# A change to a kernel

A Trainium2 kernel in Tile for eight cores. Each change is traced through the code before it is run; then its result is given, and at the end why.

## The inputs

From the reference program:

~~~python
kernel_name = 'mk_perceiver_d1_seqx_r4_670a15'
~~~

The reference program's inputs, by name, type and shape, before any split over the cores:

~~~text
x: bfloat16 [4, 256, 256]
ctx_1024: bfloat16 [4, 4096, 256]
L0_xattn_w1_w: bfloat16 [256, 256]
L0_xattn_w1_b: bfloat16 [256]
L0_xattn_w2_w: bfloat16 [256, 512]
L0_xattn_w2_b: bfloat16 [256]
L0_attn_q_w: bfloat16 [256, 256]
L0_attn_q_b: bfloat16 [256]
L0_attn_k_w: bfloat16 [256, 256]
L0_attn_k_b: bfloat16 [256]
L0_attn_v_w: bfloat16 [256, 256]
L0_attn_v_b: bfloat16 [256]
L0_attn_o_w: bfloat16 [256, 256]
L0_attn_o_b: bfloat16 [256]
L0_ffn_gate_w: bfloat16 [8, 256]
L0_ffn_wg: bfloat16 [8, 1024, 256]
L0_ffn_wu: bfloat16 [8, 1024, 256]
L0_ffn_wd: bfloat16 [8, 256, 1024]
~~~

## The kernel

This version passes the check below. Parts that the changes do not touch are left out, as marked.

~~~python
import ml_dtypes
import numpy as np
from concourse import bass, mybir
from concourse.replica_groups import get_hbm_peer
BF = mybir.dt.bfloat16
F32 = mybir.dt.float32
I32 = mybir.dt.int32
ACTF = mybir.ActivationFunctionType
OP = mybir.AluOpType
AX = mybir.AxisListType
GROUPS = [list(range(8))]
NEG = -1.0e30
CAP = 64
# ... lines 14 to 16 left out
        "x": (pair, None, None),
        "ctx_1024": (pair, "hbm", None),
    }
def kernel(tc, ins, outs):
    nc = tc.nc
    PE = nc.tensor
    V = nc.vector
    A = nc.scalar
    G = nc.gpsimd
    ident_np = np.eye(128, dtype=np.float32)
    tri_np = np.triu(np.ones((128, 128), np.float32), 1)
    iota_np = np.tile(np.arange(1, 129, dtype=np.float32)[None, :], (128, 1))
    parity = (np.arange(128) // 16) % 2
    par_np = np.stack([1 - parity, parity], axis=1).astype(np.float32)
    const_np = np.concatenate([ident_np, tri_np, iota_np, par_np], axis=1).astype(ml_dtypes.bfloat16)
    q = np.arange(128) % 64
    blk = np.arange(128) // 64
    k = np.arange(128)
    ok = (k[None, :] >= q[:, None]) & (k[None, :] <= q[:, None] + 64)
    first = ok & ((blk[:, None] == 1) | (k[None, :] >= 64))
    mask_np = np.where(np.stack([first, ok]), 0.0, NEG).astype(ml_dtypes.bfloat16)
    const_d = nc.inline_tensor(const_np, name="const_tab")
    mask_d = nc.inline_tensor(mask_np, name="mask_tab")
    with (
        tc.tile_pool(name="sb", bufs=1) as sb,
        tc.tile_pool(name="wk", bufs=2) as wk,
        tc.tile_pool(name="pT", bufs=1, space=bass.MemoryType.PSUM) as pT,
    ):
        def T(shape, dt, name):
            return sb.tile(shape, dt, name=name)
        ring = {"lo": 0, "hi": 2}
        def bank(i, name):
            return pT.tile([128, 512], F32, name=name, tag=f"b{i}")
        def ps2(name="s"):
            ring["lo"] = (ring["lo"] + 1) % 4
            return bank((ring["lo"] + 3) % 4, name)
        def ps(name="m"):
            ring["hi"] = (ring["hi"] + 1) % 4
            return bank(4 + (ring["hi"] + 3) % 4, name)
        def pt(name="t"):
            return ps(name)[:].bitcast(BF)
        wgT = T([128, 2, 1024], BF, "wgT")
        wuT = T([128, 2, 1024], BF, "wuT")
        wdT = T([128, 8, 256], BF, "wdT")
        cst = T([128, 386], BF, "cst")
        x_bf = T([128, 2, 256], BF, "x_bf")
        ctx = T([128, 16, 256], BF, "ctx")
        w1T = T([128, 2, 256], BF, "w1T")
        ctxT = T([128, 2, 2048], BF, "ctxT")
        w2T = T([128, 4, 256], BF, "w2T")
        wT = {nm: T([128, 2, 256], BF, "wT_" + nm) for nm in ("q", "k", "v", "o")}
        mask = T([128, 128], BF, "mask")
        wgn = T([128, 8, 256], BF, "wgn")
        wun = T([128, 8, 256], BF, "wun")
        wdn = T([128, 2, 1024], BF, "wdn")
        wsrc = {nm: ins[f"L0_ffn_{nm}"] for nm in ("wg", "wu", "wd")}
        xin = ins["x"][0]
        csrc = ins["ctx_1024"][0]
        cnat = csrc.rearrange("(n p) d -> p n d", p=128)
        def expert_view(nm, e):
            return wsrc[nm][bass.ds(e, 1), :, :].rearrange("a (n p) d -> p (a n) d", p=128)
        with tc.manual_schedule(engines={mybir.EngineType.SP, mybir.EngineType.Activation}):
            nc.sync.dma_start_transpose(out=w1T[:], in_=ins["L0_xattn_w1_w"][:, :])
            apid = A.partition_id()
            ahalf = apid % 2
            A.dma_start(out=x_bf[:, 1, :], in_=xin[bass.ds(128 - ahalf * 128, 128), :])
            A.dma_start(out=x_bf[:, 0, :], in_=xin[bass.ds(ahalf * 128, 128), :])
            pid = nc.sync.partition_id()
            half = pid % 2
            for i in range(2):
                nc.sync.dma_start_transpose(out=ctxT[:, :, 1024 * i : 1024 * i + 1024], in_=csrc[1024 * i : 1024 * i + 1024, :])
            for i in range(2):
                nc.sync.dma_start(out=ctx[:, 8 * i : 8 * i + 8, :], in_=cnat[:, 8 * i : 8 * i + 8, :])
            nc.sync.dma_start_transpose(out=w2T[:], in_=ins["L0_xattn_w2_w"][:, :])
            for nm in ("q", "k", "v", "o"):
                nc.sync.dma_start_transpose(out=wT[nm][:], in_=ins[f"L0_attn_{nm}_w"][:, :])
            nc.sync.dma_start(out=mask[:], in_=mask_d[bass.ds(half, 1), :, :].rearrange("a p k -> (a p) k"))
            for nm, dst in (("wg", wgn), ("wu", wun), ("wd", wdn)):
                nc.sync.dma_start(out=dst[:], in_=expert_view(nm, pid))
            A.preload_act_table_set("natural_log_exp_and_others")
# ... lines 97 to 111 stand in the diff
        ones = T([128, 128], BF, "ones")
        V.memset(ones[:], 1.0)
        one = ones[0:1, :]
        zero = T([128, 512], BF, "zero")
        V.memset(zero[:], 0.0)
        epsb = T([128, 1], F32, "epsb")
# ... lines 118 to 125 stand in the diff
            st = wk.tile([128, 6], F32, name="st" + nm)
            mv = wk.tile([128, 2], F32, name="mv" + nm)
            rs = wk.tile([128, 1], F32, name="rs" + nm)
            V.bn_stats(out=st[:], in_=src)
            V.bn_aggr(out=mv[:], in_=st[:])
            A.activation(rs[:], mv[:, 1:2], ACTF.Ln, bias=epsb[:, 0:1])
            A.activation(rs[:], rs[:], ACTF.Exp, scale=-0.5)
            return mv, rs
        def layernorm(src, dst, nm):
            mv, rs = rstd(src, nm)
            V.tensor_scalar(dst, src, mv[:, 0:1], rs[:, 0:1], OP.subtract, OP.mult)
        h1 = T([128, 2, 256], BF, "h1")
        b1c = T([128, 2], F32, "b1c")
        h1T = T([128, 2, 256], BF, "h1T")
        bfT = T([128, 2, 256], BF, "bfT")
        negm = T([128, 2, 2], F32, "negm")
        ssum = T([128, 2, 2, 2], F32, "ssum")
        negM = T([128, 2], F32, "negM")
        av = T([128, 2, 2], F32, "av")
        cv = T([128, 2, 2], F32, "cv")
        stot = T([128, 2], F32, "stot")
        rtot = T([128, 2], F32, "rtot")
        lse = T([128, 2], F32, "lse")
        zA = T([128, 130], F32, "zA")
        zB = T([128, 128], F32, "zB")
        rA = T([128, 130], F32, "rA")
        rB = T([128, 128], F32, "rB")
        zs = {1: zA[:].bitcast(BF)[:, 0:256], 0: zB[:].bitcast(BF)}
        zr = {0: rA[:].bitcast(BF)[:, 0:256], 1: rB[:].bitcast(BF)}
        units = [(1, 0), (1, 1), (0, 0), (0, 1)]
        cps, sps, pr, ptp, prT, ozp, oTt, z0 = {}, {}, {}, {}, {}, {}, {}, {}
        def s_mm(u, c):
            t, kh = units[u]
            sps[u, c] = bank(2 * (u % 2) + c, "s")
            for dc in range(2):
                k0 = 1024 * kh + 512 * c
                PE.matmul(sps[u, c][:], lhsT=bfT[:, dc, t * 128 : t * 128 + 128], rhs=ctxT[:, dc, k0 : k0 + 512], start=dc == 0, stop=dc == 1)
        cm = {}
        def s_max(u, c):
            t, kh = units[u]
            cm[u, c] = wk.tile([128, 1], F32, name=f"cm{c}")
            V.tensor_reduce(cm[u, c][:], sps[u, c][:], AX.X, OP.max, negate=True)
            if c == 1:
                V.tensor_tensor(negm[:, t, kh : kh + 1], cm[u, 0][:], cm[u, 1][:], OP.min)
        def s_exp(u, c):
            t, kh = units[u]
            pr[u, c] = wk.tile([128, 4, 128], BF, name=f"pr{c}")
            A.activation(
                pr[u, c][:].rearrange("p a b -> p (a b)"), sps[u, c][:], ACTF.Exp,
                bias=negm[:, t, kh : kh + 1], accum_out=ssum[:, t, kh, c : c + 1],
            )
        def stats_max(t):
            V.tensor_tensor(negM[:, t : t + 1], negm[:, t, 0:1], negm[:, t, 1:2], OP.min)
            A.activation(av[:, t, :], negm[:, t, :], ACTF.Exp, bias=negM[:, t : t + 1], scale=-1.0)
        def stats_sum(t):
            V.tensor_mul(ssum[:, t], av[:, t, :].unsqueeze(2).to_broadcast([128, 2, 2]), ssum[:, t])
            V.tensor_reduce(stot[:, t : t + 1], ssum[:, t].rearrange("p a b -> p (a b)"), AX.X, OP.add)
        def stats_end(t):
            A.activation(lse[:, 1 - t : 2 - t], stot[:, t : t + 1], ACTF.Ln)
            V.reciprocal(rtot[:, t : t + 1], stot[:, t : t + 1])
            V.tensor_scalar_mul(cv[:, t, :], av[:, t, :], rtot[:, t : t + 1])
            V.tensor_sub(zA[:, 129 - t : 130 - t], lse[:, 1 - t : 2 - t], negM[:, t : t + 1])
        def pt_mm(u, c):
            ptp[u, c] = bank(4 + c, "pp")[:].bitcast(BF)
            for j in range(4):
                tr(ptp[u, c][:, j * 128 : j * 128 + 128], pr[u, c][:, j, :])
        def pt_cp(u, c, op):
            prT[u, c] = wk.tile([128, 4, 128], BF, name=f"prT{c}")
            op(prT[u, c][:].rearrange("p a b -> p (a b)"), ptp[u, c][:, 0:512])
        def o_mm(u):
            t, kh = units[u]
            ozp[u] = bank(6 + u % 2, "oz")
            for dc in range(2):
# ... lines 199 to 206 stand in the diff
        def z_out(u):
            t, kh = units[u]
            if kh == 0:
                z0[t] = wk.tile([128, 256], F32, name="z0")
                A.mul(z0[t][:], ozp[u][:, 256:512], cv[:, t, 0:1])
            else:
                V.scalar_tensor_tensor(zs[t], ozp[u][:, 256:512], cv[:, t, 1:2], z0[t][:], OP.mult, OP.add)
        def send(dst, src, stream):
            with tc.collective(replica_groups=GROUPS, shared_outs=[dst[:]], sems=1, stream=stream) as cc:
                (recv,) = cc.sems
                for arm in tc.SwitchCoreId(engines=[mybir.EngineType.Pool], n=128):
                    peer = get_hbm_peer(arm.pa)
                    cc.remote_dma(
                        dst[:], src[:], remote_sem=recv, pid=peer.peer_pid,
                        routing_id=peer.peer_routing_id, dma_engine_mask=peer.peer_dma_mask,
                    )
# ... lines 223 to 230 stand in the diff
        wp = T([128, 2], F32, "wp")
        wo = T([128, 2], F32, "wo")
# ... lines 233 to 256 stand in the diff
        wgt = T([128, 8], F32, "wgt")
        wov = T([128, 8], F32, "wov")
        cntf = T([1, 1], F32, "cntf")
# ... lines 260 to 289 stand in the diff
        def make_base(t):
            basep[t] = bank(4 + t, "bs")
            PE.matmul(basep[t][:, 0:256], lhsT=one, rhs=b2r[:], start=True, stop=False)
            PE.matmul(basep[t][:, 0:256], lhsT=ident, rhs=x_bf[:, t, :], start=False, stop=False)
            for dc in range(2):
                PE.matmul(basep[t][:, 0:256], lhsT=h1T[:, dc, t * 128 : t * 128 + 128], rhs=w2T[:, dc, :], start=False, stop=False)
        DV, AC = V.tensor_copy, A.copy
# ... lines 297 to 303 stand in the diff
            hp, bp = {}, {}
            def bf_tr(t):
                hp[t] = bank(7 - t, "hp")[:].bitcast(BF)
                for dc in range(2):
                    tr(hp[t][:, dc * 128 : dc * 128 + 128], h1[:, t, dc * 128 : dc * 128 + 128])
            def bf_cp(t):
                DV(h1T[:, :, t * 128 : t * 128 + 128], hp[t][:, 0:256].rearrange("p (a b) -> p a b", a=2))
            def bf_mm(t):
                bp[t] = bank(5 - t, "bp")
                for kc in range(2):
                    for dc in range(2):
                        PE.matmul(bp[t][:, kc * 128 : kc * 128 + 128], lhsT=w1T[:, dc, kc * 128 : kc * 128 + 128], rhs=h1T[:, dc, t * 128 : t * 128 + 128], start=dc == 0, stop=dc == 1)
# ... lines 316 to 324 stand in the diff
            bf_tr(0)
            bf_out(1)
            bf_cp(0)
            s_mm(0, 0)
# ... lines 329 to 334 stand in the diff
            s_mm(1, 1)
            s_exp(0, 0)
            s_exp(0, 1)
            s_max(1, 0)
            s_max(1, 1)
            s_mm(2, 0)
            pt_mm(0, 0)
            s_mm(2, 1)
            pt_mm(0, 1)
            pt_cp(0, 0, DV)
            s_max(2, 0)
            s_exp(1, 0)
# ... lines 347 to 412 stand in the diff
            V.tensor_scalar_mul(dg[:, 0, :], ident, wp[:, 0:1])
            V.tensor_scalar_mul(dg[:, 1, :], ident, wo[:, 1:2])
            V.tensor_scalar_mul(dg[:, 2, :], ident, wp[:, 1:2])
            z_mm(3)
            PE.matmul(basep[0][:, 0:256], lhsT=dg[:, 0, :], rhs=zr[0], start=False, stop=True)
            PE.matmul(basep[1][:, 0:256], lhsT=dg[:, 1, :], rhs=zs[1], start=False, stop=False)
# ... lines 419 to 455 stand in the diff
                        for sq in range(2):
                            PE.matmul(
                                sb_[j][sq * 64 : sq * 64 + 64, (2 * c + e) * 128 : (2 * c + e) * 128 + 128],
                                lhsT=QT[32 * j : 32 * j + 32, c, e, sq * 64 : sq * 64 + 64],
# ... lines 460 to 559 stand in the diff
            V.tensor_reduce(den[:], wgt[:], AX.X, OP.add)
            V.reciprocal(den[:], den[:])
# ... lines 562 to 588 stand in the diff
                if ic == 3:
                    wtp = pt()
                    for c in range(4):
                        tr(wtp[:, c * 128 : c * 128 + 128], W0[:, c].rearrange("p e s -> p (e s)"))
                    A.copy(W0T[:].rearrange("p a b -> p (a b)"), wtp[:, 0:512])
        ys = T([128, 4, 256], BF, "ys")
        for c in range(4):
            p = ps()
            for ic in range(8):
                PE.matmul(p[:, 0:256], lhsT=hid[:, ic, 128 * c : 128 * c + 128], rhs=wdT[:, ic, :], start=ic == 0, stop=ic == 7)
            (V.tensor_copy if c % 2 == 0 else A.copy)(ys[:, c, :], p[:, 0:256])
        for k in range(2):
            part = ye[:, 2 * k : 2 * k + 2, :]
            with tc.collective(replica_groups=GROUPS, shared_outs=[part], sems=1, stream=f"ret{k}") as cc:
                (recv,) = cc.sems
                inc = cc.remote_dma_broadcast_einops(part, ys[:, 2 * k : 2 * k + 2, :], remote_sem=recv, rearrange="R (S p) c f -> S (R p) c f")
                cc.wait_inc(recv, inc, acquire=[part])
        cnt = nc.values_load(cnti[0:1, 0:1], engines=[eng.PE, eng.Activation, eng.DVE, eng.SP, eng.Pool], min_val=0, max_val=128)
        with tc.If(cnt > CAP):
            h3T2 = T([128, 2, 128], BF, "h3T2")
            acc = T([128, 256], F32, "acc")
            V.tensor_copy(acc[:], x2[:])
            p = pt()
            for dc in range(2):
                tr(p[:, dc * 128 : dc * 128 + 128], h3[:, dc * 128 : dc * 128 + 128])
            V.tensor_copy(h3T2[:].rearrange("p a b -> p (a b)"), p[:, 0:256])
            with tc.For_i(0, 8, 1) as e:
                raw = {}
                for nm, shape in (("wg", [128, 8, 256]), ("wu", [128, 8, 256]), ("wd", [128, 2, 1024])):
                    raw[nm] = wk.tile(shape, BF, name="raw_" + nm)
                    nc.sync.dma_start(out=raw[nm][:], in_=expert_view(nm, e))
                gt = wk.tile([128, 2, 1024], BF, name="ov_g")
                ut = wk.tile([128, 2, 1024], BF, name="ov_u")
                dt_ = wk.tile([128, 8, 256], BF, name="ov_d")
                for k in range(6):
                    expert_part(k, (raw["wg"], raw["wu"], raw["wd"]), (gt, ut, dt_), (V.tensor_copy, A.copy))
                hd_ = wk.tile([128, 8, 128], BF, name="ov_h")
                for ic in range(8):
                    pg, pu = ps("g"), ps("u")
                    for w, dst in ((gt, pg), (ut, pu)):
                        for hc in range(2):
                            PE.matmul(dst[:, 0:128], lhsT=w[:, hc, ic * 128 : ic * 128 + 128], rhs=h3T2[:, hc, :], start=hc == 0, stop=hc == 1)
                    sg = wk.tile([128, 128], BF, name="ov_s")
                    A.activation(sg[:], pg[:, 0:128], ACTF.Silu)
                    V.tensor_mul(hd_[:, ic, :], sg[:], pu[:, 0:128])
                p = ps()
                for ic in range(8):
                    PE.matmul(p[:, 0:256], lhsT=hd_[:, ic, :], rhs=dt_[:, ic, :], start=ic == 0, stop=ic == 7)
                V.scalar_tensor_tensor(acc[:], p[:, 0:256], wov[:, bass.ds(e, 1)], acc[:], OP.mult, OP.add)
            V.tensor_copy(x2[:], acc[:])
        p = ps()
        for c in range(4):
            PE.matmul(p[:, 0:256], lhsT=W0T[:, c, :], rhs=ye[:, c, :], start=c == 0, stop=c == 3)
# ... lines 642 to 651 stand in the diff
~~~

## The check

Each version is built for the chip and then run in the instruction-level simulator with its race detector on. The run must end, and the outputs must be finite and agree with the reference within bounds. A version can fail by a data race, a semaphore race, a deadlock, NaN or inf, wrong values, a read of memory that it has not written, or a refusal by the build. The simulator fills memory that was never written with NaN and refuses most reads of bytes that still belong to an earlier tile. Tile gives a tile its slot at its first write; tiles of one tag take their slots in the order in which the code first writes them, while other ready work may be reordered; a deadlock over slots is found when the kernel is built.

## Change 1, to the kernel above

~~~diff
--- before.py
+++ after.py
@@ -97,15 +97,17 @@
         G.dma_start(out=cst[:], in_=const_d[:, :])
         b1r = T([2, 128], BF, "b1r")
         G.dma_start(out=b1r[:], in_=ins["L0_xattn_w1_b"].rearrange("(n p) -> n p", p=128))
-        brow = T([6, 128], BF, "brow")
+        brow = T([8, 128], BF, "brow")
         b2r = T([1, 256], BF, "b2r")
         obr = T([1, 256], BF, "obr")
         gaten = T([8, 256], BF, "gaten")
+        wno = T([128, 2, 256], BF, "wno")
+        G.dma_start(out=gaten[:], in_=ins["L0_ffn_gate_w"][:, :])
+        for r, nm in ((0, "v"), (2, "q"), (4, "k"), (6, "o")):
+            G.dma_start(out=brow[r : r + 2, :], in_=ins[f"L0_attn_{nm}_b"].rearrange("(n p) -> n p", p=128))
         G.dma_start(out=b2r[:], in_=ins["L0_xattn_w2_b"].rearrange("(a n) -> a n", a=1))
-        for r, nm in ((0, "v"), (2, "q"), (4, "k")):
-            G.dma_start(out=brow[r : r + 2, :], in_=ins[f"L0_attn_{nm}_b"].rearrange("(n p) -> n p", p=128))
         G.dma_start(out=obr[:], in_=ins["L0_attn_o_b"].rearrange("(a n) -> a n", a=1))
-        G.dma_start(out=gaten[:], in_=ins["L0_ffn_gate_w"][:, :])
+        G.dma_start(out=wno[:], in_=ins["L0_attn_o_w"].rearrange("(n p) d -> p n d", p=128))
         ident = cst[:, 0:128]
         tri = cst[:, 128:256]
         iota = cst[:, 256:384]
@@ -118,8 +120,8 @@
         V.memset(epsb[:], 1e-5)
         def tr(dst, src):
             PE.transpose(dst, src, ident[0 : src.shape[0], 0 : src.shape[0]])
-        def warm(n, pool=ps2):
-            p = pool("warm")
+        def warm(n, b):
+            p = bank(b, "warm")
             for _ in range(n):
                 PE.matmul(p[:, 0:512], lhsT=zero[:, 0:128], rhs=zero[:], start=True, stop=True)
         def rstd(src, nm):
@@ -199,8 +201,8 @@
                 for j in range(8):
                     PE.matmul(ozp[u][:, dc * 128 : dc * 128 + 128], lhsT=ctx[:, 8 * kh + j, dc * 128 : dc * 128 + 128], rhs=prT[u, j // 4][:, j % 4, :], start=j == 0, stop=j == 7)
             oTt[u] = wk.tile([128, 2, 128], BF, name="oT")
-        def o_cp(u):
-            A.copy(oTt[u][:].rearrange("p a b -> p (a b)"), ozp[u][:, 0:256])
+        def o_cp(u, op):
+            op(oTt[u][:].rearrange("p a b -> p (a b)"), ozp[u][:, 0:256])
         def z_mm(u):
             for dc in range(2):
                 PE.matmul(ozp[u][:, 256:512], lhsT=oTt[u][:, dc, :], rhs=w2T[:, 2 + dc, :], start=dc == 0, stop=dc == 1)
@@ -223,8 +225,8 @@
                 cc.wait_inc(recv, 16, acquire=[dst[:]])
         gT = T([128, 2, 8], BF, "gT")
         pm = T([128, 2], F32, "pm")
-        bcol = T([128, 6], F32, "bcol")
-        bvb = T([128, 2], BF, "bvb")
+        bcol = T([128, 8], F32, "bcol")
+        bvb = T([128, 8], BF, "bvb")
         bqm = T([128, 2], F32, "bqm")
         obr2 = T([1, 256], BF, "obr2")
         cb = T([128, 2], F32, "cb")
@@ -233,24 +235,27 @@
         dg = T([128, 3, 128], BF, "dg")
         x1 = T([128, 2, 256], BF, "x1")
         h2 = T([128, 2, 256], BF, "h2")
-        h2T = T([128, 2, 192], BF, "h2T")
+        h2o = T([128, 2, 128], BF, "h2o")
+        h2p = T([128, 2, 64], BF, "h2p")
         QT = T([128, 2, 2, 128], BF, "QT")
         KT = T([128, 2, 192], BF, "KT")
         Va = T([128, 2, 16, 32], BF, "Va")
         G.memset(Va[:], 1.0)
         nm4 = [T([128, 4], BF, f"nm4_{j}") for j in range(4)]
-        Pw = T([128, 4, 4, 128], BF, "Pw")
-        PwT = T([128, 16, 128], BF, "PwT")
+        Pw = [T([128, 4, 128], BF, f"Pw{j}") for j in range(4)]
+        PwT = [T([128, 4, 128], BF, f"PwT{j}") for j in range(4)]
         rec = T([128, 16, 1], F32, "rec")
         att = T([128, 16, 16], BF, "att")
         attT = T([128, 2, 128], BF, "attT")
         x2 = T([128, 256], BF, "x2")
-        x2T = T([128, 2, 128], BF, "x2T")
+        x1T = T([128, 2, 128], BF, "x1T")
+        wog = T([128, 2, 2, 8], BF, "wog")
+        rowg = T([1, 2, 8], BF, "rowg")
         h3 = T([128, 256], BF, "h3")
         top = T([128, 8], F32, "top")
         sel = T([128, 8], BF, "sel")
         pos = T([128, 8], F32, "pos")
-        S0 = T([128, 8, CAP], BF, "S0")
+        S0 = [T([128, 4, CAP], BF, f"S0{i}") for i in range(2)]
         nv1 = T([128, 1], F32, "nv1")
         ew = T([128, 8], F32, "ew")
         den = T([128, 1], F32, "den")
@@ -260,30 +265,26 @@
         cnti = T([1, 1], I32, "cnti")
         W0 = T([128, 4, 8, 16], BF, "W0")
         W0T = T([128, 4, 128], BF, "W0T")
-        xs = T([128, 8, 2, CAP], BF, "xs")
-        xe = T([128, 8, 2, CAP], BF, "xe")
+        xs = [T([128, 8, CAP], BF, f"xs{i}") for i in range(2)]
+        xe = [T([128, 8, CAP], BF, f"xe{i}") for i in range(2)]
         ye = T([128, 4, 256], BF, "ye")
         allr = T([128, 8, 256], BF, "allr")
         gsum = T([8, 1], F32, "gsum")
         gcen = T([8, 256], BF, "gcen")
         gscr = T([8, 256], BF, "gscr")
-        def expert_piece(k, ops=None):
-            expert_part(k, (wgn, wun, wdn), (wgT, wuT, wdT), ops or (A.copy, A.copy))
-        eps = {}
-        def expert_half(k, h):
-            if h == 0:
-                eps[k] = ps2("eh")[:].bitcast(BF)
-            expert_part(k, (wgn, wun, wdn), (wgT, wuT, wdT), (A.copy, A.copy), eps[k], (h,))
-        def expert_part(k, raw, dst, ops, p=None, halves=(0, 1)):
+        def expert_piece(k, b, ops=None):
+            p = bank(b, "ep")[:].bitcast(BF)
+            expert_part(k, (wgn, wun, wdn), (wgT, wuT, wdT), ops or (A.copy, A.copy), p)
+        def expert_part(k, raw, dst, ops, p=None):
             if p is None:
                 p = pt("ep")
             src, out, m = raw[k // 2], dst[k // 2], k % 2
-            for i in [4 * h + n for h in halves for n in range(4)]:
+            for i in range(8):
                 if k < 4:
                     tr(p[:, i * 128 : i * 128 + 128], src[:, i, m * 128 : m * 128 + 128])
                 else:
                     tr(p[:, i * 128 : i * 128 + 128], src[:, i % 2, (4 * m + i // 2) * 128 : (4 * m + i // 2) * 128 + 128])
-            for h in halves:
+            for h in range(2):
                 view = out[:, m, 512 * h : 512 * h + 512] if k < 4 else out[:, 4 * m + 2 * h : 4 * m + 2 * h + 2, :].rearrange("p a b -> p (a b)")
                 ops[h](view, p[:, 512 * h : 512 * h + 512])
         basep = {}
@@ -297,7 +298,7 @@
         eng = mybir.EngineType
         with tc.manual_schedule(engines={eng.PE, eng.Activation, eng.DVE}):
             G.tensor_scalar(pm[:], cst[:, 384:386], 0.25, None, OP.mult)
-            warm(9)
+            warm(9, 0)
             ln = {t: rstd(x_bf[:, t, :], f"a{t}") for t in (1, 0)}
             for t in (1, 0):
                 V.tensor_scalar(h1[:, t, :], x_bf[:, t, :], ln[t][0][:, 0:1], ln[t][1][:, 0:1], OP.subtract, OP.mult)
@@ -316,9 +317,11 @@
             def bf_out(t):
                 for kc in range(2):
                     V.tensor_scalar(bfT[:, kc, t * 128 : t * 128 + 128], bp[t][:, kc * 128 : kc * 128 + 128], b1c[:, kc : kc + 1], 1.0 / 16.0, OP.add, OP.mult)
+            A.activation(gscr[:], gaten[:], ACTF.Copy, scale=-1.0 / 256.0, accum_out=gsum[:])
+            A.activation(gcen[:], gaten[:], ACTF.Identity, bias=gsum[:, 0:1])
             bf_tr(1)
             tr(hp[1][:, 512:514], b1r[:])
-            warm(1)
+            warm(1, 0)
             bf_cp(1)
             DV(b1c[:], hp[1][:, 512:514])
             bf_mm(1)
@@ -329,6 +332,13 @@
             s_mm(0, 1)
             s_max(0, 0)
             bf_mm(0)
+            gcp = bank(6, "gp")[:].bitcast(BF)
+            for dc in range(2):
+                tr(gcp[:, dc * 8 : 8 + dc * 8], gcen[:, dc * 128 : dc * 128 + 128])
+            tr(gcp[:, 16:24], brow[:])
+            A.copy(gT[:].rearrange("p a b -> p (a b)"), gcp[:, 0:16])
+            A.copy(bcol[:], gcp[:, 16:24])
+            A.copy(bvb[:], gcp[:, 16:24])
             s_max(0, 1)
             bf_out(0)
             s_mm(1, 0)
@@ -347,66 +357,56 @@
             s_exp(1, 1)
             pt_cp(0, 1, DV)
             s_max(2, 1)
-            o_mm(0)
             s_mm(3, 0)
             pt_mm(1, 0)
             s_mm(3, 1)
             pt_mm(1, 1)
+            o_mm(0)
             s_exp(2, 0)
             s_exp(2, 1)
             pt_cp(1, 0, DV)
             s_max(3, 0)
+            s_max(3, 1)
             pt_cp(1, 1, DV)
-            s_max(3, 1)
-            o_cp(0)
             stats_max(1)
+            o_cp(0, AC)
             stats_sum(1)
-            for buf in (rA[0:1, 0:1], rB[0:1, 0:1], xe[0:1, 0, 0, 0:1], ye[0:1, 0, 0:1], ye[0:1, 2, 0:1], allr[0:1, 0, 0:1], allr[64:65, 0, 0:1], allr[96:97, 0, 0:1]):
+            for buf in (rA[0:1, 0:1], rB[0:1, 0:1], xe[0][0:1, 0, 0:1], xe[1][0:1, 0, 0:1], ye[0:1, 0, 0:1], ye[0:1, 2, 0:1], allr[0:1, 0, 0:1], allr[64:65, 0, 0:1], allr[96:97, 0, 0:1]):
                 G.tensor_copy(buf, negm[0:1, 0, 1:2])
-            o_mm(1)
-            z_mm(0)
             pt_mm(2, 0)
             pt_mm(2, 1)
-            stats_end(1)
-            o_cp(1)
+            o_mm(1)
+            s_exp(3, 0)
+            s_exp(3, 1)
             pt_cp(2, 0, DV)
             pt_cp(2, 1, DV)
-            s_exp(3, 0)
-            s_exp(3, 1)
-            z_out(0)
-            z_mm(1)
-            stats_max(0)
-            z_out(1)
-            btp = bank(0, "bt")[:].bitcast(BF)
-            tr(btp[:, 0:6], brow[:])
-            A.copy(bcol[:], btp[:, 0:6])
-            A.copy(bvb[:], btp[:, 0:2])
-            A.activation(gscr[:], gaten[:], ACTF.Copy, scale=-1.0 / 256.0, accum_out=gsum[:])
-            G.tensor_scalar(gcen[:], gaten[:], gsum[:, 0:1], None, OP.add)
-            o_mm(2)
-            o_cp(2)
+            stats_end(1)
+            o_cp(1, DV)
+            z_mm(0)
             pt_mm(3, 0)
             pt_mm(3, 1)
+            z_mm(1)
+            z_out(0)
+            stats_max(0)
             pt_cp(3, 0, DV)
             stats_sum(0)
             pt_cp(3, 1, DV)
+            z_out(1)
             stats_end(0)
             send(rA, zA, "pairA")
+            o_mm(2)
+            o_cp(2, AC)
+            o_mm(3)
             z_mm(2)
             z_out(2)
-            o_mm(3)
             V.tensor_scalar_mul(bqm[:], pm[:], bcol[:, 3:4])
             make_base(0)
             make_base(1)
-            qwp = bank(1, "gp")[:].bitcast(BF)
-            for dc in range(2):
-                tr(qwp[:, dc * 8 : 8 + dc * 8], gcen[:, dc * 128 : dc * 128 + 128])
             for t in range(2):
                 V.tensor_sub(cb[:, t : t + 1], zA[:, 129 - t : 130 - t], rA[:, 128 + t : 129 + t])
             V.tensor_scalar_min(cb[:], cb[:], 80.0)
             A.activation(cb[:], cb[:], ACTF.Exp)
-            o_cp(3)
-            A.copy(gT[:].rearrange("p a b -> p (a b)"), qwp[:, 0:16])
+            o_cp(3, AC)
             V.tensor_scalar_add(wp[:], cb[:], 1.0)
             V.reciprocal(wp[:], wp[:])
             V.tensor_mul(wo[:], wp[:], cb[:])
@@ -419,37 +419,44 @@
             z_out(3)
             send(rB, zB, "pairB")
             V.scalar_tensor_tensor(x1[:, 0, :], zs[0], wo[:, 0:1], basep[0][:, 0:256], OP.mult, OP.add)
-            sb_ = [ps2("sw")[:] for _ in range(4)]
+            sb_ = [bank(j, "sw")[:] for j in range(4)]
             for j in range(2):
                 PE.matmul(sb_[j], lhsT=ident, rhs=mask[:].unsqueeze(1).to_broadcast([128, 4, 128]), start=True, stop=True)
             PE.matmul(basep[1][:, 0:256], lhsT=dg[:, 2, :], rhs=zr[1], start=False, stop=True)
             for j in range(2, 4):
                 PE.matmul(sb_[j], lhsT=ident, rhs=mask[:].unsqueeze(1).to_broadcast([128, 4, 128]), start=True, stop=True)
+            expert_piece(0, 6)
             ln = {0: rstd(x1[:, 0, :], "b0"), 1: rstd(basep[1][:, 0:256], "b1")}
             V.tensor_scalar(h2[:, 0, :], x1[:, 0, :], ln[0][0][:, 0:1], ln[0][1][:, 0:1], OP.subtract, OP.mult)
+            hp = bank(7, "hp")[:].bitcast(BF)
+            for dc in range(2):
+                tr(hp[:, dc * 128 : dc * 128 + 128], h2[:, 0, dc * 128 : dc * 128 + 128])
+            A.copy(h2o[:].rearrange("p a b -> p (a b)"), hp[:, 0:256])
             V.tensor_scalar(h2[:, 1, :], basep[1][:, 0:256], ln[1][0][:, 0:1], ln[1][1][:, 0:1], OP.subtract, OP.mult)
-            hp = pt()
-            for dc in range(2):
-                tr(hp[:, dc * 128 : dc * 128 + 128], h2[:, 0, dc * 128 : dc * 128 + 128])
-            V.tensor_copy(h2T[:, :, 64:192], hp[:, 0:256].rearrange("p (a b) -> p a b", a=2))
-            hp = pt()
+            hp = bank(4, "hp")[:].bitcast(BF)
             for dc in range(2):
                 tr(hp[:, dc * 128 : dc * 128 + 128], h2[:, 1, dc * 128 : dc * 128 + 128])
-            V.tensor_copy(h2T[:, :, 0:64], hp[:, 0:256].rearrange("p (a b) -> p a b", a=2)[:, :, 64:128])
-            qps = [ps("qp") for _ in range(2)]
+            V.tensor_copy(h2p[:], hp[:, 0:256].rearrange("p (a b) -> p a b", a=2)[:, :, 64:128])
+            qps = [bank(5 + c, "qp") for c in range(2)]
             for c in range(2):
                 for dc in range(2):
-                    PE.matmul(qps[c][:, 0:128], lhsT=wT["q"][:, dc, c * 128 : c * 128 + 128], rhs=h2T[:, dc, 64:192], start=dc == 0, stop=dc == 1)
-            kps = [ps("kp") for _ in range(2)]
+                    PE.matmul(qps[c][:, 0:128], lhsT=wT["q"][:, dc, c * 128 : c * 128 + 128], rhs=h2o[:, dc, :], start=dc == 0, stop=dc == 1)
+            kps = [bank(7 if c == 0 else 4, "kp") for c in range(2)]
             for c in range(2):
-                for dc in range(2):
-                    PE.matmul(kps[c][:, 0:192], lhsT=wT["k"][:, dc, c * 128 : c * 128 + 128], rhs=h2T[:, dc, :], start=dc == 0, stop=dc == 1)
+                for a, b, src in ((64, 192, h2o), (0, 64, h2p)):
+                    for dc in range(2):
+                        PE.matmul(kps[c][:, a:b], lhsT=wT["k"][:, dc, c * 128 : c * 128 + 128], rhs=src[:, dc, :], start=dc == 0, stop=dc == 1)
             for e in range(2):
                 V.tensor_scalar(QT[:, 0, e, :], qps[0][:, 0:128], bcol[:, 2:3], pm[:, e : e + 1], OP.add, OP.mult)
                 A.activation(QT[:, 1, e, :], qps[1][:, 0:128], ACTF.Identity, bias=bqm[:, e : e + 1], scale=pm[:, e : e + 1])
             V.tensor_scalar_add(KT[:, 0, :], kps[0][:, 0:192], bcol[:, 4:5])
             A.activation(KT[:, 1, :], kps[1][:, 0:192], ACTF.Identity, bias=bcol[:, 5:6])
-            expert_piece(0, (V.tensor_copy, V.tensor_copy))
+            vp = bank(5, "vp")
+            for dc in range(2):
+                PE.matmul(vp[:, 256:512], lhsT=h2o[:, dc, :], rhs=wT["v"][:, dc, :], start=dc == 0, stop=dc == 1)
+            for r0, src in ((0, h2p[:]), (64, h2o[:, :, 0:64])):
+                for dc in range(2):
+                    PE.matmul(vp[r0 : r0 + 64, 0:256], lhsT=src[:, dc, :], rhs=wT["v"][:, dc, :], start=dc == 0, stop=dc == 1)
             for j in range(4):
                 for c in range(2):
                     for e in range(2):
@@ -460,100 +467,118 @@
                                 rhs=KT[32 * j : 32 * j + 32, c, sq * 64 : sq * 64 + 128],
                                 start=False, stop=True, skip_group_check=True,
                             )
-            vp = ps("vp")
-            for sq in (1, 0):
-                for dc in range(2):
-                    PE.matmul(vp[:, sq * 256 : sq * 256 + 256], lhsT=h2T[:, dc, sq * 64 : sq * 64 + 128], rhs=wT["v"][:, dc, :], start=dc == 0, stop=dc == 1)
             for sq in range(2):
                 A.copy(Va[:, sq, :, 0:16], vp[:, sq * 256 : sq * 256 + 256].rearrange("p (h d) -> p h d", d=16))
-            wpt = {}
+            rp = bank(6, "rp")
+            for dc in range(2):
+                tr(rp[:].bitcast(BF)[:, dc * 128 : dc * 128 + 128], x1[:, 0, dc * 128 : dc * 128 + 128])
+            for dc in range(2):
+                for oc in range(2):
+                    PE.matmul(rp[:, 256 + dc * 8 : 264 + dc * 8], lhsT=wno[:, oc, dc * 128 : dc * 128 + 128], rhs=gT[:, oc, :], start=oc == 0, stop=oc == 1)
+            A.copy(x1T[:].rearrange("p a b -> p (a b)"), rp[:].bitcast(BF)[:, 0:256])
+            wogp = rp[:, 256:272].rearrange("p (a b) -> p a b", a=2)
+            A.copy(wog[:, 0], wogp)
             def w_sub(j):
                 PE.matmul(sb_[j], lhsT=ident, rhs=nm4[j][:].unsqueeze(2).to_broadcast([128, 4, 128]), start=False, stop=True, skip_group_check=True)
+            def w_max(j):
+                V.tensor_reduce(nm4[j][:], sb_[j].rearrange("p (g n) -> p g n", g=4), AX.X, OP.max, negate=True)
             def w_exp(j):
-                A.activation(Pw[:, j].rearrange("p a b -> p (a b)"), sb_[j], ACTF.Exp)
-            def w_tr(j, op):
-                p = pt("wpt")
+                A.activation(Pw[j][:].rearrange("p a b -> p (a b)"), sb_[j], ACTF.Exp)
+            def w_tr(j, b, op):
+                p = bank(b, "wpt")[:].bitcast(BF)
                 for g in range(4):
-                    tr(p[:, g * 128 : g * 128 + 128], Pw[:, j, g, :])
-                op(PwT[:, 4 * j : 4 * j + 4, :].rearrange("p a b -> p (a b)"), p[:, 0:512])
+                    tr(p[:, g * 128 : g * 128 + 128], Pw[j][:, g, :])
+                op(PwT[j][:].rearrange("p a b -> p (a b)"), p[:, 0:512])
             def w_pv(j):
                 for g in range(4):
                     hd = 8 * (g // 2) + 2 * j + g % 2
                     for sq in range(2):
-                        PE.matmul(po[sq * 64 : sq * 64 + 64, hd, 0:17], lhsT=PwT[:, 4 * j + g, sq * 64 : sq * 64 + 64], rhs=Va[:, sq, hd, 0:17], start=True, stop=True)
-            for j in range(4):
-                V.tensor_reduce(nm4[j][:], sb_[j].rearrange("p (g n) -> p g n", g=4), AX.X, OP.max, negate=True)
+                        PE.matmul(po[sq * 64 : sq * 64 + 64, hd, 0:17], lhsT=PwT[j][:, g, sq * 64 : sq * 64 + 64], rhs=Va[:, sq, hd, 0:17], start=True, stop=True)
+            w_max(0)
             w_sub(0)
+            w_exp(0)
+            w_max(1)
             w_sub(1)
-            obp = ps("obp")
+            w_exp(1)
+            obp = bank(7, "obp")
             for dc in range(2):
                 PE.matmul(obp[0:1, 0:256], lhsT=bvb[:, dc : dc + 1], rhs=wT["o"][:, dc, :], start=dc == 0, stop=dc == 1)
-            w_exp(0)
-            w_exp(1)
+            w_max(2)
+            w_tr(0, 5, V.tensor_copy)
             w_sub(2)
+            w_exp(2)
+            V.tensor_sub(wog[:, 1], wogp, wog[:, 0])
+            w_max(3)
+            w_tr(1, 6, V.tensor_copy)
             w_sub(3)
+            w_exp(3)
             V.tensor_add(obr2[:], obp[0:1, 0:256], obr[:])
-            w_tr(0, V.tensor_copy)
-            w_exp(2)
-            w_exp(3)
-            w_tr(1, V.tensor_copy)
-            expert_piece(1)
-            po = ps("pw")[:].rearrange("p (h d) -> p h d", d=32)
+            pl = bank(0, "pl")
+            for dc in range(2):
+                PE.matmul(pl[0:1, 16:24], lhsT=bvb[:, 6 + dc : 7 + dc], rhs=gT[:, dc, :], start=dc == 0, stop=False)
+            for dc in range(2):
+                for hl in range(2):
+                    PE.matmul(pl[0:1, 16:24], lhsT=bvb[:, dc : dc + 1], rhs=wog[:, hl, dc, :], start=False, stop=dc + hl == 2)
+            A.copy(rowg[:, 0], pl[0:1, 16:24])
+            V.tensor_sub(rowg[:, 1], pl[0:1, 16:24], rowg[:, 0])
+            po = bank(4, "pw")[:].rearrange("p (h d) -> p h d", d=32)
             w_pv(0)
-            w_tr(2, V.tensor_copy)
+            w_tr(2, 7, V.tensor_copy)
             w_pv(1)
-            w_tr(3, V.tensor_copy)
+            w_tr(3, 5, V.tensor_copy)
+            expert_piece(1, 1)
             w_pv(2)
             w_pv(3)
-            expert_piece(2)
-            warm(1)
+            for dc in range(2):
+                PE.matmul(pl[:, 0:8], lhsT=x1T[:, dc, :], rhs=gT[:, dc, :], start=dc == 0, stop=False)
+            for hl in range(2):
+                PE.matmul(pl[:, 0:8], lhsT=one, rhs=rowg[:, hl, :], start=False, stop=False)
+            px = bank(6, "px")
+            PE.matmul(px[:, 0:256], lhsT=ident, rhs=x1[:, 0, :], start=True, stop=False)
+            PE.matmul(px[:, 0:256], lhsT=one, rhs=obr2[:], start=False, stop=False)
+            expert_piece(2, 2)
             V.reciprocal(rec[:], po[:, :, 16:17])
             V.tensor_mul(att[:], po[:, :, 0:16], rec[:].to_broadcast([128, 16, 16]))
-            px = ps("px")
-            PE.matmul(px[:, 0:256], lhsT=ident, rhs=x1[:, 0, :], start=True, stop=False)
-            PE.matmul(px[:, 0:256], lhsT=one, rhs=obr2[:], start=False, stop=False)
-            ap_ = pt()
+            ap_ = bank(5, "ap")[:].bitcast(BF)
             for dc in range(2):
                 tr(ap_[:, dc * 128 : dc * 128 + 128], att[:].rearrange("p h d -> p (h d)")[:, dc * 128 : dc * 128 + 128])
             V.tensor_copy(attT[:].rearrange("p a b -> p (a b)"), ap_[:, 0:256])
-            expert_half(3, 0)
+            warm(1, 3)
+            for dc in range(2):
+                for hl in range(2):
+                    PE.matmul(pl[:, 0:8], lhsT=attT[:, dc, :], rhs=wog[:, hl, dc, :], start=False, stop=dc + hl == 2)
             for dc in range(2):
                 PE.matmul(px[:, 0:256], lhsT=attT[:, dc, :], rhs=wT["o"][:, dc, :], start=False, stop=dc == 1)
-            A.copy(x2[:], px[:, 0:256])
-            expert_half(3, 1)
-            ln3 = rstd(px[:, 0:256], "c")
-            xp = pt()
-            for dc in range(2):
-                tr(xp[:, dc * 128 : dc * 128 + 128], x2[:, dc * 128 : dc * 128 + 128])
-            expert_half(4, 0)
-            V.tensor_copy(x2T[:].rearrange("p a b -> p (a b)"), xp[:, 0:256])
-            pl = ps("pl")
-            warm(1)
-            for dc in range(2):
-                PE.matmul(pl[:, 0:8], lhsT=x2T[:, dc, :], rhs=gT[:, dc, :], start=dc == 0, stop=dc == 1)
-            warm(2)
-            expert_half(4, 1)
             V.max(out=top[:], in_=pl[:, 0:8])
             V.tensor_scalar(sel[:], pl[:, 0:8], top[:, 1:2], None, OP.is_ge)
-            V.tensor_scalar(h3[:], x2[:], ln3[0][:, 0:1], ln3[1][:, 0:1], OP.subtract, OP.mult)
-            pc = ps("pc")
+            A.copy(x2[:], px[:, 0:256])
+            ln3 = rstd(px[:, 0:256], "c")
+            pc = bank(4, "pc")
             PE.matmul(pc[:, 0:8], lhsT=tri, rhs=sel[:], start=True, stop=True)
-            warm(2)
+            warm(1, 3)
+            expert_piece(3, 1)
             V.scalar_tensor_tensor(pos[:], pc[:, 0:8], 1.0, sel[:], OP.add, OP.mult)
-            dp = [ps("dp") for _ in range(2)]
-            for hh in range(2):
+            dp = {(hc, hh): bank((7, 5, 2, 3)[2 * hh + hc], "dp") for hh in range(2) for hc in range(2)}
+            def slots(hh):
                 V.tensor_tensor(
-                    S0[:, 4 * hh : 4 * hh + 4, :], iota[:, 0:CAP].unsqueeze(1).to_broadcast([128, 4, CAP]),
+                    S0[hh][:], iota[:, 0:CAP].unsqueeze(1).to_broadcast([128, 4, CAP]),
                     pos[:, 4 * hh : 4 * hh + 4].unsqueeze(2).to_broadcast([128, 4, CAP]), OP.is_equal,
                 )
+            slots(0)
+            V.tensor_scalar(h3[:], x2[:], ln3[0][:, 0:1], ln3[1][:, 0:1], OP.subtract, OP.mult)
+            slots(1)
+            for hh in range(2):
                 for hc in range(2):
-                    PE.matmul(dp[hc][:, 256 * hh : 256 * hh + 256], lhsT=h3[:, hc * 128 : hc * 128 + 128], rhs=S0[:, 4 * hh : 4 * hh + 4, :].rearrange("p e s -> p (e s)"), start=True, stop=True)
-            V.tensor_copy(xs[:, :, 0, :], dp[0][:].rearrange("p (e s) -> p e s", e=8))
-            A.copy(xs[:, :, 1, :], dp[1][:].rearrange("p (e s) -> p e s", e=8))
+                    PE.matmul(dp[hc, hh][:, 0:256], lhsT=h3[:, hc * 128 : hc * 128 + 128], rhs=S0[hh][:].rearrange("p e s -> p (e s)"), start=True, stop=True)
+            for hh in range(2):
+                V.tensor_copy(xs[0][:, 4 * hh : 4 * hh + 4, :].rearrange("p e s -> p (e s)"), dp[0, hh][:, 0:256])
+                A.copy(xs[1][:, 4 * hh : 4 * hh + 4, :].rearrange("p e s -> p (e s)"), dp[1, hh][:, 0:256])
             PE.matmul(pc[0:1, 16:24], lhsT=ones[:, 0:1], rhs=sel[:], start=True, stop=True)
-            warm(1)
             V.tensor_scalar(nv1[:], top[:, 0:1], ln3[1][:, 0:1], -1.0, OP.mult, OP.mult)
             A.activation(ew[:], pl[:, 0:8], ACTF.Exp, bias=nv1[:, 0:1], scale=ln3[1][:, 0:1])
+            A.preload_act_table_set("silu_and_others")
+            expert_piece(4, 2, (V.tensor_copy, A.copy))
+            expert_piece(5, 3, (V.tensor_copy, V.tensor_copy))
             V.tensor_reduce(cntf[:], pc[0:1, 16:24], AX.X, OP.max)
             V.tensor_copy(cnti[:], cntf[:])
             V.tensor_mul(wgt[:], ew[:], sel[:])
@@ -562,27 +587,25 @@
             V.tensor_scalar_mul(wgt[:], wgt[:], den[:, 0:1])
             V.tensor_scalar(wov[:], pos[:], float(CAP), None, OP.is_gt)
             V.tensor_mul(wov[:], wov[:], wgt[:])
-            V.tensor_mul(
-                W0[:].rearrange("p c e s -> p e c s"), S0[:].rearrange("p e (c s) -> p e c s", s=16),
-                wgt[:].unsqueeze(2).unsqueeze(3).to_broadcast([128, 8, 4, 16]),
-            )
-            A.preload_act_table_set("silu_and_others")
-            expert_piece(5, (V.tensor_copy, V.tensor_copy))
-            warm(1)
-        with tc.collective(replica_groups=GROUPS, shared_outs=[xe[:]], sems=1, stream="disp") as cc:
-            (recv,) = cc.sems
-            inc = cc.remote_dma_broadcast_einops(
-                xe[:].rearrange("p r c s -> p r (c s)"), xs[:].rearrange("p e c s -> p e (c s)"),
-                remote_sem=recv, rearrange="R p S f -> S p R f",
-            )
-            cc.wait_inc(recv, inc, acquire=[xe[:]])
+            for hh in range(2):
+                V.tensor_mul(
+                    W0[:, :, 4 * hh : 4 * hh + 4, :].rearrange("p c e s -> p e c s"), S0[hh][:].rearrange("p e (c s) -> p e c s", s=16),
+                    wgt[:, 4 * hh : 4 * hh + 4].unsqueeze(2).unsqueeze(3).to_broadcast([128, 4, 4, 16]),
+                )
+            warm(1, 1)
+        for hc in range(2):
+            with tc.collective(replica_groups=GROUPS, shared_outs=[xe[hc][:]], sems=1, stream=f"disp{hc}") as cc:
+                (recv,) = cc.sems
+                inc = cc.remote_dma_broadcast_einops(xe[hc][:], xs[hc][:], remote_sem=recv, rearrange="R p S f -> S p R f")
+                cc.wait_inc(recv, inc, acquire=[xe[hc][:]])
         hid = T([128, 8, 512], BF, "hid")
         with tc.manual_schedule(engines={eng.PE, eng.Activation, eng.DVE}):
             for ic in range(8):
                 pg, pu = (ps2("g")[:], ps2("u")[:]) if ic % 2 == 0 else (ps("g")[:], ps("u")[:])
-                for w, dst in ((wgT, pg), (wuT, pu)):
-                    for hc in range(2):
-                        PE.matmul(dst, lhsT=w[:, hc, ic * 128 : ic * 128 + 128], rhs=xe[:, :, hc, :].rearrange("p r (c s) -> p c r s", s=16), start=hc == 0, stop=hc == 1)
+                order = [(hc, i) for hc in range(2) for i in range(2)] if ic == 0 else [(hc, i) for i in range(2) for hc in range(2)]
+                for hc, i in order:
+                    w, dst = ((wgT, pg), (wuT, pu))[i]
+                    PE.matmul(dst, lhsT=w[:, hc, ic * 128 : ic * 128 + 128], rhs=xe[hc][:].rearrange("p r (c s) -> p c r s", s=16), start=hc == 0, stop=hc == 1)
                 sg = wk.tile([128, 512], BF, name="sg")
                 A.activation(sg[:], pg, ACTF.Silu)
                 V.tensor_mul(hid[:, ic, :], sg[:], pu)
@@ -642,10 +665,14 @@
         fin = T([128, 256], BF, "fin")
         V.tensor_add(fin[:], p[:, 0:256], x2[:])
         osrc = outs[0][:, :, :].flatten().rearrange("(r p f) -> p r f", r=8, p=128)
+        parts = []
         for k, (a, b) in enumerate(((0, 64), (64, 96), (96, 128))):
             part = allr[a:b]
             with tc.collective(replica_groups=GROUPS, shared_outs=[part], sems=1, stream=f"gath{k}") as cc:
                 (recv,) = cc.sems
                 inc = cc.remote_dma_broadcast_einops(part, fin[a:b, :], remote_sem=recv, repeat="R p f -> S p R f")
                 cc.wait_inc(recv, inc, acquire=[part])
-            (A if k == 1 else nc.sync).dma_start(out=osrc[a:b], in_=part)
+            parts.append((a, b, part))
+        with tc.manual_schedule(engines={eng.SP}):
+            for a, b, part in parts:
+                nc.sync.dma_start(out=osrc[a:b], in_=part)
~~~

### Trace

1. Hunks in order.
 - Gpsimd loads: `brow` grows to [8,128], `wno` [128,2,256] is new, and the loads are reordered.
 - `warm` takes a bank number and `o_cp` takes an op.
 - Tiles: `bcol` and `bvb` get 8 columns; `h2T` splits into `h2o`/`h2p`; `Pw`, `PwT`, `S0`, `xs`, `xe` become lists; `x1T`, `wog`, `rowg` are new.
 - `expert_piece` takes a bank and `expert_half` goes.
 - The gate and bias transposes move early into bank 6; the o/z/pt order changes.
 - The window attention gets fixed banks, and router logits are built from `x1T`, `rowg` and `attT`.
 - Dispatch splits into `disp0` and `disp1`.
 - The final output DMAs all move to SP.

2. Early gate block. gpsimd loads `gaten` and four 2-row pieces of `brow` (rows 0, 2, 4, 6 for v, q, k, o). ScalarE writes `gsum` by `accum_out`, then `gcen` with `bias=gsum[:, 0:1]`; both are tracked tiles. `tr(gcp[:, 16:24], brow[:])` turns [8,128] into [128,8]. Column counts are even, so each 2-byte pair fills an aligned word. Bank 6 goes `hp[1]` → `gcp` → `ozp[0]`. `hp[1]` is last read by `DV(b1c...)`, ahead of `bf_mm(1)`; the three `A.copy` reads of `gcp` stand before `s_exp(0, 0)`, far ahead of `o_mm(0)`. Columns 2:4 and 4:6 still hold q and k.

3. Could the new order of softmax units make a cycle over slots? `prT` has two slots per tag: unit 2's copy needs unit 0's released by `o_mm(0)`. On PE that stands after `pt_mm(1, 1)`, needing only `pt_cp(0, *)`, which V issues earlier. `pt_cp(3, *)` needs `o_mm(1)`, which waits only on `pt_cp(1, *)`. `pr` unit 3 needs `pt_mm(1, *)`, already ahead. `oT` for unit 2 needs `z_mm(0)`, ahead of `o_mm(2)`. Banks: `ozp[2]` (6) needs `z_out(0)` and `ozp[3]` (7) needs `z_out(1)`; both precede in code. `z_out(0)` reads `cv[:, 1]`, written by `stats_end(1)` before it. Every wait points backward, so no cycle forms here.

4. Send of `zA`: `z_out(1)` and `stats_end(0)` both stand before `send(rA, zA, "pairA")`, so both statistics columns and the data are written first.

5. Banks through projections. Bank 6: `ozp[2]`, `expert_piece(0, 6)`, `qps[1]`, `rp`, `w_tr(1)`, `px`. Bank 7: `ozp[3]`, `hp`, `kps[0]`, `obp`, `w_tr(2)`, `dp`. Bank 4: `basep[0]`, `hp`, `kps[1]`, `po`, `pc`. Bank 5: `basep[1]`, `qps[0]`, `vp`, `w_tr(0)`, `w_tr(3)`, `ap`, `dp`. One sensitive handover is `rp` to `w_tr(1, 6, ...)`: `V.tensor_sub(wog[:, 1], wogp, wog[:, 0])` is the last reader of `rp`, and is traced before `w_tr(1)`. On V it precedes `w_max(3)` and the `PwT[1]` copy; it needs `A.copy(wog[:, 0], wogp)`, queued before `w_exp(0)`. It closes.

6. Split keys. Old columns 0:64 were the previous block, 64:192 the own rows. `kps[c][:, 64:192]` takes `h2o`, `0:64` takes `h2p`; each is a closed group, and the second `start` clears bits, not data. For V, `vp[:, 256:512]` covers rows 64..191. `vp[0:64, 0:256]` takes `h2p`, and `vp[64:128, 0:256]` takes `h2o[:, :, 0:64]`. That is rows 0..127 for sq 0. The M=64 outputs begin at partitions 0 and 64, which are legal column tiles.

7. `rp` holds transposes in bytes 0..511 and fp32 columns 256..271. A transpose clears the bank's bits but all four stand before the matmul groups, and each of those opens with `start=oc == 0`. No open partial sum is cleared.

8. `pl` in bank 0. Could the row group and logit group spoil each other? Row group on `pl[0:1, 16:24]`: two matmuls with `bvb[:, 6 + dc]`, then four with `wog`, stop at dc=1, hl=1 (sum 2). Then come the reads into `rowg`, and only later `pl[:, 0:8]` with `start` at dc=0. The Trainium skill's PSUM page says a second `first_mm` harms a still open group; here the first is closed. The second runs 2 + 2 + 4 matmuls with no other start in bank 0: `warm` uses 3 and 1, experts 1, 2, 3, `px` 6. `sb_[0]`, the earlier holder, is last read by `w_exp(0)`.

9. Is the algebra the old one? `wno` has o rows on partitions, so `lhsT=wno[:, oc, dc slice]` with `gT[:, oc]` gives W_o^T·g on d. Then x1·g + att·(W_o^T g) + b_v·W_o^T g + b_o·g equals x2·g. `wog` and `rowg` carry a high part and a residual, so rounding to bf16 costs little; `gT` is bf16 as before. `top` and `ew` read the same quantity, with less rounding than through `x2`.

10. Router tail banks: `dp` uses 7, 5, 2, 3. Bank 2's `expert_piece(2, 2)` copies on ScalarE precede; bank 3 held `warm`, which needs no reader. `expert_piece(4, 2)` and `(5, 3)` follow the `xs` copies of `dp[0,1]` and `dp[1,1]`. `expert_piece(3, 1)` follows piece 1's copies. Eight bf16 transposes fill exactly 2048 bytes. The second write in `pc`, columns 16:24, is after `pos` reads 0:8, and clearing leaves data.

11. `dp[hc, hh][:, 0:256]` is 4 experts × 64, matching `xs[hc][:, 4*hh:4*hh+4, :]`; both halves are written before dispatch. `W0` uses matching `S0[hh]` halves. The Silu table preload now comes after `ew`, and only copies follow it until Silu.

12. Dispatch: each `xe[hc]` is [128,8,64], the rank pattern is the old one with a 64-element tail, and each has its own recv semaphore, stream and wait. Both receive buffers get a prior gpsimd write. Whether a ninth stream name meets some limit is not shown. The `hid` loop at ic=0 interleaves two groups, but `pg` and `pu` are in banks 0 and 1, each starting at hc=0; rhs is 4·8·16 = 512 columns.

13. Final DMAs: `parts` holds slices acquired by their own waits; the SP list issues them in arrival order and nothing earlier depends on them. Remaining callers of `expert_part` in the overflow branch pass no `p`, which yields `pt("ep")`. SBUF growth is around 1 KiB; the total is not near the limit on the visible tiles.

14. Weighing: no fault found. The riskiest new access is the long-lived `pl` bank with two groups; it closes through `stop=dc + hl == 2` ahead of the next start and the separate banks of everything in between. The extra stream and smaller dispatch rows remain the unknown. The forecast is a pass.

Verdict before the run: it passes the check (chance of passing: 82 in 100).

### Result

The version passed the check.

## Why change 1 passed

A near version read memory that it had not written, or went out of bounds:

~~~text
concourse.bass_interp.WorkerFailure: Worker process crashed during simulation: 5 (exit code 1), 7 (exit code 1)
Worker 5 raised RuntimeError: Attempt to read data for sbuf tensor zA_178 (id: 44) accessed memory that's partially uninitialized
(The other workers' errors are in this exception's `raised`, and on stderr.)
~~~

From that version to this one:

~~~diff
--- before.py
+++ after.py
@@ -390,11 +390,11 @@
             stats_max(0)
             pt_cp(3, 0, DV)
+            stats_sum(0)
+            pt_cp(3, 1, DV)
             z_out(1)
-            pt_cp(3, 1, DV)
+            stats_end(0)
             send(rA, zA, "pairA")
             o_mm(2)
             o_cp(2, AC)
-            stats_sum(0)
-            stats_end(0)
             o_mm(3)
             z_mm(2)
~~~

The place that broke in the near version is `send(rA, zA, "pairA")`. It reads all of `src[:]`, so all 130 columns of `zA` must be written first. `z_out(1)` fills columns 0 to 127 through `zs[1]`. The statistics come from `stats_end`, which writes `zA[:, 129 - t : 130 - t]`: column 128 for `t` = 1 and column 129 for `t` = 0. In the passing version `stats_end(1)` stands well before the send, and `stats_sum(0)` and `stats_end(0)` now stand just before it.

The near version sent first and ran `stats_sum(0)` and `stats_end(0)` after `o_cp(2, AC)`. Column 129 was then unwritten when the remote DMA read `zA`, and a later write cannot serve an earlier read. The message says this: `sbuf tensor zA_178` "accessed memory that's partially uninitialized". It names the tensor but not the column; `z_out(1)` and `stats_end(1)` stand before the send in both versions, so the moved lines leave column 129 as the only gap. The peer would need that column too, as `rA[:, 128 + t : 129 + t]` with `t` = 1.

The deciding rule, that a send reads the whole source as written so far, comes from the code and the message. The checks in the trace of banks, slots and the dispatch agree with the clean run. Behaviour on a chip is not run.

The trace in hindsight. The forecast was right. Step 4 decided it: it puts `z_out(1)` and `stats_end(0)` before the send, though it leaves out `stats_end(1)`, which writes column 128.

Step 3, "`o_mm(1)`, which waits only on `pt_cp(1, *)`": it also needs bank 7 freed by `bf_cp(0)` and the `ctx` load; both come earlier, so no cycle follows. The same step's "needing only `pt_cp(0, *)`" for `o_mm(0)` also leaves out the `ctx` load and bank 6, freed by the copies of `gcp`; these come earlier too.

Step 7, "all four stand before the matmul groups": `rp` gets two transposes; four is its matmul count.

Step 13, "in arrival order": the SP list follows the fixed order of `parts`.

Step 13's space verdict rests on no formed total. Step 14 ranked `pl` above the send that broke nearby. The pass settles, for the build and simulator, the nine streams, the space and the split dispatch.

To carry over. When producers are moved around a send of a whole tile, list every column the send reads and find its writer ahead of the send, statistics columns packed beside the data included.
